# A change to a kernel

A Trainium2 kernel in raw Bass. Each change is traced through the code before it is run; then its result is given, and at the end why.

## The inputs

From the reference program:

~~~python
kernel_name = 'mk_perceiver_d4_seqx_r4_9edc8f'
~~~

The reference program's inputs, by name, type and shape:

~~~text
x: float32 [64, 32, 256]
ctx_1024: float32 [64, 257, 256]
fside_1x1xSxS2_0: float32 [1, 1, 32, 257]
mask_BxS2_ik0: int32 [64, 257]
mask_Bx1x1xS2_bf1: bool [64, 1, 1, 257]
L0_xattn_Wq_c: float32 [256, 256]
L0_xattn_bq_c: float32 [256]
L0_xattn_Wk_s: float32 [256, 256]
L0_xattn_bk_s: float32 [256]
L0_xattn_Wv_s: float32 [256, 256]
L0_xattn_bv_s: float32 [256]
L0_xattn_Wq_s: float32 [256, 256]
L0_xattn_bq_s: float32 [256]
L0_xattn_Wk_c: float32 [256, 256]
L0_xattn_bk_c: float32 [256]
L0_xattn_Wv_c: float32 [256, 256]
L0_xattn_bv_c: float32 [256]
L0_xattn_Wg: float32 [256, 512]
L0_xattn_bg: float32 [256]
L0_attn_w_q: float32 [256, 256]
L0_attn_w_k: float32 [256, 256]
L0_attn_w_v: float32 [256, 256]
L0_attn_w_o: float32 [256, 256]
L0_attn_b_o: float32 [256]
L0_ffn_ln_scale: float32 [256]
L0_ffn_ln_bias: float32 [256]
L0_ffn_attn_w: float32 [256, 256]
L0_ffn_attn_b: float32 [256]
L0_ffn_gate_w: float32 [8, 256]
L0_ffn_w1: float32 [8, 256, 1024]
L0_ffn_b1: float32 [8, 1024]
L0_ffn_w2: float32 [8, 1024, 256]
L0_ffn_b2: float32 [8, 256]
L0_ffn_next_w: float32 [256, 256]
L0_ffn_next_b: float32 [256]
L1_xattn_Wq: float32 [256, 256]
L1_xattn_bq: float32 [256]
L1_xattn_Wk: float32 [256, 256]
L1_xattn_bk: float32 [256]
L1_xattn_Wv: float32 [256, 256]
L1_xattn_bv: float32 [256]
L1_xattn_Wo: float32 [256, 256]
L1_xattn_bo: float32 [256]
L1_attn_Wq: float32 [512, 256]
L1_attn_bq: float32 [512]
L1_attn_Wk: float32 [512, 256]
L1_attn_bk: float32 [512]
L1_attn_Wv: float32 [512, 256]
L1_attn_bv: float32 [512]
L1_attn_Wo: float32 [256, 512]
L1_attn_bo: float32 [256]
L1_ffn_gamma: float32 [256]
L1_ffn_beta: float32 [256]
L1_ffn_w_q: float32 [2048, 256]
L1_ffn_keys: float32 [8, 64, 2, 128]
L1_ffn_key_in: float32 [4096, 256]
L1_ffn_key_out: float32 [4096, 256]
L2_xattn_Wq: float32 [256, 256]
L2_xattn_bq: float32 [256]
L2_xattn_Wk: float32 [256, 256]
L2_xattn_bk: float32 [256]
L2_xattn_Wv: float32 [256, 256]
L2_xattn_bv: float32 [256]
L2_xattn_Wo: float32 [256, 256]
L2_xattn_bo: float32 [256]
L2_attn_q_w: float32 [256, 256]
L2_attn_q_b: float32 [256]
L2_attn_k_w: float32 [256, 256]
L2_attn_k_b: float32 [256]
L2_attn_v_w: float32 [256, 256]
L2_attn_v_b: float32 [256]
L2_attn_o_w: float32 [256, 256]
L2_attn_o_b: float32 [256]
L2_ffn_router_w: float32 [8, 256]
L2_ffn_experts_bias: float32 [8]
L2_ffn_w1: float32 [8, 256, 512]
L2_ffn_w3: float32 [8, 256, 512]
L2_ffn_w2: float32 [8, 512, 256]
L2_ffn_sw1: float32 [1, 256, 512]
L2_ffn_sw3: float32 [1, 256, 512]
L2_ffn_sw2: float32 [1, 512, 256]
L3_xattn_Wq: float32 [256, 16, 16]
L3_xattn_Wk: float32 [256, 16, 16]
L3_xattn_Wv: float32 [256, 16, 16]
L3_xattn_Wo: float32 [16, 16, 256]
L3_attn_W_kqv: float32 [256, 768]
L3_attn_b_kqv: float32 [768]
L3_attn_W_proj: float32 [256, 256]
L3_attn_b_proj: float32 [256]
L3_attn_slopes: float32 [16]
L3_ffn_router_w: float32 [8, 256]
L3_ffn_router_bias: float32 [8]
L3_ffn_sw1: float32 [256, 512]
L3_ffn_sw3: float32 [256, 512]
L3_ffn_sw2: float32 [512, 256]
L3_ffn_ew1: float32 [8, 256, 256]
L3_ffn_ew2: float32 [8, 256, 256]
~~~

## The kernel

This version passes the check below. Parts that the changes do not touch are left out, as marked.

~~~python
from contextlib import ExitStack
import numpy as np
import concourse.bass as bass
from concourse import mybir
from concourse.alu_op_type import AluOpType as ALU
ACT = mybir.ActivationFunctionType
F32 = mybir.dt.float32
BF16 = mybir.dt.bfloat16
I32 = mybir.dt.int32
U8 = mybir.dt.uint8
U32 = mybir.dt.uint32
X = mybir.AxisListType.X
P = 128
D = 256
C = D // P
B = 64
S = 32
KEYS = 257
T = B * S
NT = T // P
BT = P // S
H = 16
HD = D // H
# ... lines 24 to 61 left out
    where, at = {}, 0
# ... lines 63 to 65 left out
    table = np.concatenate([np.asarray(a, np.float32) for a in parts.values()], axis=1)
    return np.ascontiguousarray(table), where, np.stack([lo, hi], axis=1).reshape(-1)
# ... lines 68 to 78 left out
    def table(self, name, rows=P):
        at, n = self.where[name]
        return self.const[0:rows, at:at + n]
# ... lines 82 to 100 left out
    def wait_for_pack(self, engine):
        engine.wait_ge(self.pack_loaded[self.number], 16)
def semaphores(nc, tag, names):
    return {n: nc.alloc_semaphore(f"{tag}_{n}") for n in names.split()}
LN_SEMS = "var_ready stats_ready mean_ready rstd_ready xn_ready"
def wait(engine, sem, n):
    engine.wait_ge(sem, n)
    engine.nop(nofuse=True)
def layer_norm_root(pool, nc, s, n, mean, rstd, minus_half):
    wait(pool, s["mean_ready"], n)
    nc.gpsimd.tensor_scalar(mean[:, 1:2], mean[:, 1:2], EPS, None, ALU.add).then_inc(s["var_ready"], 1)
    pool.wait_ge(s["var_ready"], n)
    nc.gpsimd.tensor_tensor(rstd, mean[:, 1:2], minus_half, ALU.pow).then_inc(s["rstd_ready"], 1)
def after(engine, sem, count, alone=False):
    if isinstance(count, int) and count < 1:
        return
    if alone:
        wait(engine, sem, count)
    else:
        engine.wait_ge(sem, count)
def staged_tiles(engine, turn, count=NT):
# ... lines 122 to 130 left out
def norm_stats(dve, nc, s, n, x_tile, stats, mean):
    nc.vector.bn_stats(stats, x_tile).then_inc(s["stats_ready"], 1)
    wait(dve, s["stats_ready"], n)
    nc.vector.bn_aggr(mean, stats).then_inc(s["mean_ready"], 1)
def normed(dve, nc, s, n, x_tile, xn, mean, rstd):
    dve.wait_ge(s["rstd_ready"], n)
    nc.vector.tensor_scalar(xn, x_tile, mean[:, 0:1], rstd, ALU.subtract, ALU.mult).then_inc(s["xn_ready"], 1)
# ... lines 138 to 140 left out
def self_attention(core, tag, rope=False, alibi=False):
    nc = core.nc
    R, HH = 4, 2
    HE = HD + 1
    QA = 2 if rope else 1
    XA = QA + 1
    with ExitStack() as ctx:
        def sb(name, shape, dt=F32):
            return ctx.enter_context(nc.sbuf_tensor(f"{tag}_{name}", shape, dt))
        def ps(name, shape):
            return ctx.enter_context(nc.psum_tensor(f"{tag}_{name}", shape, F32))
        s = semaphores(nc, tag, LN_SEMS + """ turned xnT_ready qk_ready qkr_ready v_ready
            qT_ready kraw_ready qrot_ready krot_ready k_turned kT_ready q_spread v_spread scores_ready biased_ready
            max_ready shifted_ready exp_ready inv_ready probs_turned o_ready ctx_normed ctxT_ready y_ready x_biased x_done
            cleared filled bias_1 bias_2 q_turned_1 q_turned_2""")
        pack = core.pack(tag)
        wt = {k: pack[k] for k in ("q", "k", "v", "o", "qr", "kr") if k in pack}
        cols = {k: pack[k] for k in ("bq", "bk", "bv", "bqr", "bkr") if k in pack}
# ... lines 159 to 165 stand in the diff
        probsT = sb("probsT", [P, R, BT, S])
        big, rinv = sb("big", [P, R, BT]), sb("rinv", [P, R, 4])
        mixed, ctxT = sb("mixed", [P, R, 4, HD]), sb("ctxT", [P, C, P])
        x_plus_bo = sb("x_plus_bo", [P, D])
        if rope:
            kraw, qrot, krot = sb("kraw", [P, C, P]), sb("qrot", [P, C, P]), sb("krot", [P, C, P])
        if alibi:
            slope = pack["slope"]
            bias = sb("bias", [P, R, S])
        ps_t = ps("ps_t", [P, 2, C, P])
        ps_qk = ps("ps_qk", [P, 2, C, P])
        ps_s = ps("ps_s", [P, R, 512])
        ps_o = ps("ps_o", [P, 512])[:, 0:R * 4 * HE].rearrange("p (r g e) -> p r g e", r=R, g=4)
        ps_y = ps_s[:, R - 1, P:P + D]
        if rope:
            ps_qkr = ps("ps_qkr", [P, 2, C, P])
            ps_v = ps_s[:, 0, P:P + D]
        else:
            ps_v = ps("ps_v", [P, 512])[:, 0:D]
        ps_v = ps_v.rearrange("p (b n) -> p b n", b=BT)
        scored = ps_s[:, :, 0:BT * S].rearrange("p r (b k) -> p r b k", b=BT)
        ident = core.table("ident")
        scores_read = s["biased_ready"] if alibi else s["shifted_ready"]
        block = ctx.enter_context(nc.Block())
        def all_turns(engine, turn):
# ... lines 191 to 198 left out
        def there(i, k):
            return not isinstance(i, int) or 0 <= i + k < NT
        def is_turn(i, k):
            return isinstance(i, int) and i == k
        def by_token(t):
            return t.rearrange("p c (b q) -> p (c b) q", b=BT)
        def turns(name):
            return core.table(name).unsqueeze(1).broadcast_to([P, C * BT, S])
# ... lines 207 to 214 left out
                nc.gpsimd.tensor_tensor(by_token(kraw[:]), by_token(kraw[:]), turns("cosine"), ALU.mult)
# ... lines 216 to 220 left out
                nc.gpsimd.tensor_tensor(kT[:, slot], kraw[:], krot[:], ALU.add).then_inc(s["kT_ready"], 1)
# ... lines 222 to 230 left out
                    nc.gpsimd.tensor_tensor(x_plus_bo[:], core.x[:, i, :], bo[:], ALU.add).then_inc(s["x_biased"], 1)
            all_turns(pool, turn)
        @block.tensor
        def _(pe):
# ... lines 235 to 272 left out
            def queries_and_keys(n, slot):
                after(pe, s["qT_ready"], n - 1)
                after(pe, s["kraw_ready"] if rope else s["kT_ready"], n - 1)
                pe.wait_ge(s["xnT_ready"], n)
                projections(n, slot, ps_qk, "qk", "qk_ready")
# ... lines 278 to 281 left out
            def values(n, slot):
# ... lines 283 to 286 left out
                for b in range(BT):
                    for c in range(C):
                        by_head = wt["v"][:, c, :].rearrange("p (a r h d) -> p a h r d", a=C, r=R, h=HH)
                        for g in range(4):
                            at = slice(32 * g, 32 * g + 32)
                            last = nc.tensor.matmul(ps_v[at, b, :], xnT[:, slot, c, S * b:S * b + S],
                                                    by_head[:, g // HH, g % HH], start=(c == 0), stop=(c == C - 1),
                                                    skip_group_check=True, tile_position=(0, 32 * g))
                last.then_inc(s["v_ready"], 1)
            def weighed_values(n, slot):
                after(pe, s["ctx_normed"], n - 1)
                pe.wait_ge(s["v_spread"], n)
                wait(pe, s["probs_turned"], n)
# ... lines 300 to 304 left out
                last.then_inc(s["o_ready"], 1)
            def output(i, n):
                pe.wait_ge(s["ctxT_ready"], n)
# ... lines 308 to 311 left out
                last.then_inc(s["y_ready"], 1)
            def turn(i, par):
                if is_turn(i, -XA):
                    core.wait_for_pack(pe)
                if there(i, 0):
                    scores(i + 1, par)
                if there(i, -1) or there(i, XA):
# ... lines 319 to 332 stand in the diff
        @block.scalar
        def _(act):
            def kept(dst, src, column):
                if column not in cols:
                    return nc.scalar.copy(dst, src)
# ... lines 338 to 355 stand in the diff
                else:
                    after(act, s["scores_ready"], n - 2)
# ... lines 358 to 364 stand in the diff
                nc.scalar.activation(shifted[:], shifted[:], ACT.Exp).then_inc(s["exp_ready"], 1)
            def spread_values(n, slot):
                after(act, s["o_ready"], n - 2)
                act.wait_ge(s["v_ready"], n)
                for g in range(4):
                    at = slice(32 * g, 32 * g + 32)
                    last = nc.scalar.copy(v_by_head[at, slot, :, :, g, 0:HD],
                                          ps_v[at].rearrange("p b (r d) -> p b r d", r=R))
                last.then_inc(s["v_spread"], 1)
# ... lines 374 to 380 stand in the diff
                if there(i, QA):
                    keep_queries_and_keys(i + QA + 1, (par + QA) % 2)
                if there(i, 1):
# ... lines 384 to 389 stand in the diff
        @block.vector
        def _(dve):
            def fill():
                nc.vector.memset(v_by_head[:], 0.0).then_inc(s["cleared"], 1)
                dve.wait_ge(s["cleared"], 1)
# ... lines 395 to 407 left out
            def norm_context(n):
                dve.wait_ge(s["o_ready"], n)
                nc.vector.reciprocal(rinv[:], ps_o[:, :, :, HD]).then_inc(s["inv_ready"], 1)
                after(dve, s["turned"], n + XA)
                dve.wait_ge(s["inv_ready"], n)
                nc.vector.tensor_tensor(mixed[:], ps_o[:, :, :, 0:HD], rinv[:].unsqueeze(3).broadcast_to([P, R, 4, HD]),
                                        ALU.mult).then_inc(s["ctx_normed"], 1)
            def less_maximum(n):
                dve.wait_ge(s["scores_ready"], n)
# ... lines 417 to 422 left out
                nc.vector.tensor_reduce(big[:], level, X, ALU.max).then_inc(s["max_ready"], 1)
                dve.wait_ge(s["max_ready"], n)
                nc.vector.tensor_tensor(shifted[:], level, big[:].unsqueeze(3).broadcast_to([P, R, BT, S]),
                                        ALU.subtract).then_inc(s["shifted_ready"], 1)
            def turn_probs(n):
                dve.wait_ge(s["exp_ready"], n)
                after(dve, s["o_ready"], n - 1)
                nc.vector.transpose(probsT[:].rearrange("p r b k -> p (r b k)"),
                                    shifted[:].rearrange("p r b k -> p (r b k)")).then_inc(s["probs_turned"], 1)
# ... lines 432 to 448 stand in the diff
                dve.wait_ge(s["y_ready"], n)
                dve.wait_ge(s["x_biased"], n)
                nc.vector.tensor_tensor(core.x[:, i - 1, :], ps_y, x_plus_bo[:], ALU.add).then_inc(s["x_done"], 1)
            def turn(i, par):
                if there(i, -1):
                    norm_context(i)
                if there(i, 0):
                    less_maximum(i + 1)
                if there(i, XA + 1):
# ... lines 458 to 471 stand in the diff
    nc = core.nc
    K2 = KEYS - 1
    R, HH = 4, 2
    with ExitStack() as ctx:
        def sb(name, shape, dt=F32):
            return ctx.enter_context(nc.sbuf_tensor(f"{tag}_{name}", shape, dt))
        def ps(name, shape):
            return ctx.enter_context(nc.psum_tensor(f"{tag}_{name}", shape, F32))
        s = semaphores(nc, tag, LN_SEMS + """ xn_turned xnT_ready q_ready qT_ready q_spread
# ... lines 481 to 486 left out
        pack = core.pack(tag)
        wt, wo = {k: pack[k] for k in "qkv"}, pack["o"]
        cols = {k: pack[k] for k in ("bq", "bk") if k in pack}
# ... lines 490 to 492 left out
        stats, mean, rstd = sb("stats", [P, 6]), sb("mean", [P, 2]), sb("rstd", [P, 1])
        xn, xnT, qT = sb("xn", [P, D]), sb("xnT", [P, C, P]), sb("qT", [P, C, P])
# ... lines 495 to 498 left out
        kT = sb("kT", [P, BT, C, KEYS])
        v = sb("v", [P, BT, 2, D])
        scores = sb("scores", [P, BT, R, KEYS])
        bias = sb("bias", [P, BT, KEYS]) if mask else pack["bias"]
        mask_raw = sb("mask_raw", [P, BT, KEYS], mask_type) if mask else None
        minus_big, rsum, rinv = sb("minus_big", [P, BT, R]), sb("rsum", [P, BT, R]), sb("rinv", [P, BT, R])
        big = sb("big", [P, BT, R])
        share, tail_share = sb("share", [P, 2, R, 32]), sb("tail_share", [P, 2, R, 32])
        shareT = sb("shareT", [P, 2, P])
        probsT = sb("probsT", [P, 2, 2, R, P])
        weighed = sb("weighed", [P, C, HH, S])
        oT = sb("oT", [P, C, BT, S])
        x_plus_bo = sb("x_plus_bo", [P, D])
        ps_s = ps("ps_s", [P, R, 512])
        ps_kv = ps("ps_kv", [P, 2, K2])
        ps_p = ps("ps_p", [P, R, P])
        ps_o, ps_x = ps("ps_o", [P, 512]), ps("ps_x", [P, 512])
        ps_out, ps_share, ps_kt = ps_o[:, 0:P], ps_o[:, P:2 * P], ps_o[:, 256:256 + C * B]
        ps_q, ps_y = ps_x[:, 0:D], ps_x[:, D:2 * D]
        ps_vt = ps_p[0:B].rearrange("p r k -> p (r k)")[:, 0:D]
        ident = core.table("ident")
# ... lines 520 to 592 left out
                            nc.gpsimd.tensor_tensor(x_plus_bo[:], core.x[:, i, :], rows["bo"][:], ALU.add).then_inc(
                                s["x_biased"], 1)
# ... lines 595 to 617 left out
                nc.tensor.transpose(ps_q[:, P:D], xn[:, P:D], ident).then_inc(s["xn_turned"], 1)
# ... lines 619 to 746 left out
            def keep_xnT(n):
                act.wait_ge(s["xn_turned"], n)
                nc.scalar.copy(xnT[:].rearrange("p c n -> p (c n)"), ps_q).then_inc(s["xnT_ready"], 1)
# ... lines 750 to 824 left out
        def _(dve):
# ... lines 826 to 843 left out
                    nc.vector.tensor_tensor(v_tail[:], ps_vt, rows["bv"][0:B], ALU.add).then_inc(s["tail_values"], 1)
# ... lines 845 to 866 left out
                    last = nc.vector.tensor_tensor(v[:, b], ps_kv[:], rows["bv"][:].unsqueeze(1).broadcast_to(
                        [P, 2, D]), ALU.add)
# ... lines 869 to 899 left out
                    nc.vector.tensor_tensor(core.x[:, i, :], ps_y, x_plus_bo[:], ALU.add).then_inc(s["x_done"], 1)
                else:
                    nc.vector.tensor_tensor(core.x[:, i, :], ps_y, core.x[:, i, :], ALU.add).then_inc(s["x_done"], 1)
# ... lines 903 to 932 left out
            maxima((1, 1))
            all_tiles(dve, turn)
            add_output(NT - 1, NT)
def complex_attention(core, tag):
# ... lines 937 to 1120 stand in the diff
    K2 = KEYS - 1
    scale = float(1.0 / np.sqrt(D))
    with ExitStack() as ctx:
        def sb(name, shape, dt=F32):
            return ctx.enter_context(nc.sbuf_tensor(f"{tag}_{name}", shape, dt))
        def ps(name):
            return ctx.enter_context(nc.psum_tensor(f"{tag}_{name}", [P, 512], F32))
        s = semaphores(nc, tag, LN_SEMS + """ cleared sel_loaded ctx_loaded
# ... lines 1129 to 1135 left out
        wt = core.pack(tag)
        wg = wt["Wg"]
        cols = {k: wt[k] for k in ("bq_c", "bk_c", "bk_s", "bq_s")}
        rows = {k: wt[k] for k in ("bv_c", "bv_s", "bg")}
        ctxT = sb("ctxT", [P, C, BT, KEYS])
# ... lines 1141 to 1143 left out
        stats, mean, rstd = sb("stats", [P, 6]), sb("mean", [P, 2]), sb("rstd", [P, 1])
        xn, xnT = sb("xn", [P, D]), sb("xnT", [P, C, P])
        qT, kT, v = sb("qT", [P, C, P]), sb("kT", [P, C, P]), sb("v", [P, D])
# ... lines 1147 to 1158 left out
        ps_t, ps_qk, ps_s1, ps_v, ps_f, ps_sel, ps_x, ps_y = (ps(f"bank{k}") for k in range(8))
        ident = core.table("ident")
# ... lines 1161 to 1183 left out
            def turn(i, now, ahead, ahead2):
                if ahead2:
                    layer_norm_root(pool, nc, s, i + 3, mean[:], rstd[:], core.table("minus_half"))
# ... lines 1187 to 1196 left out
            def chunk(oc):
                return slice(oc * P, oc * P + P)
# ... lines 1199 to 1219 left out
            def values(n):
                after(pe, s["s2c_kept"], n - 1)
                product(ps_v[:, 0:D], lambda c: xnT[:, c, :], lambda c: wt["Wv_c_T"][:, c, :]).then_inc(s["v_ready"], 1)
# ... lines 1223 to 1332 left out
            def keep_xnT(n):
                act.wait_ge(s["xn_turned"], n)
                nc.scalar.copy(xnT[:].rearrange("p c n -> p (c n)"), ps_t[:, 0:D]).then_inc(s["xnT_ready"], 1)
# ... lines 1336 to 1369 left out
            def keep_context(n):
                after(act, s["c2s_ready"], n - 1)
                act.wait_ge(s["pc_turned"], n)
                nc.scalar.copy(pcT[:].rearrange("p c n -> p (c n)"), ps_t[:, D:2 * D]).then_inc(s["pcT_ready"], 1)
# ... lines 1374 to 1425 left out
            def keep_context(n):
                dve.wait_ge(s["rows_loaded"], n * (16 * (BT + 1)))
                after(dve, s["pc_turned"], n - 1)
                dve.wait_ge(s["pc_ready"], n)
                nc.vector.scalar_tensor_tensor(pc[:], ctx_last[:], probs1[:, K2:KEYS], ps_f[:, 0:D], ALU.mult,
                                               ALU.add).then_inc(s["pc_kept"], 1)
# ... lines 1432 to 1438 left out
            def keep_values(n):
                after(dve, s["s2c_ready"], n - 1)
                dve.wait_ge(s["v_ready"], n)
                nc.vector.tensor_tensor(v[:], ps_v[:, 0:D], rows["bv_c"][:], ALU.add).then_inc(s["v_kept"], 1)
# ... lines 1443 to 1466 left out
                nc.vector.tensor_tensor(core.x[:, i, :], core.x[:, i, :], diff[:], ALU.add).then_inc(s["x_done"], 1)
# ... lines 1468 to 1496 left out
def fixed_experts_ffn(core, tag):
    nc = core.nc
    E, HID = 8, 4 * D
    HC = HID // P
    U = NT // E
    N = U * P
    w = "L0_ffn_"
    with ExitStack() as ctx:
        def sb(name, shape, dt=F32):
            return ctx.enter_context(nc.sbuf_tensor(f"{tag}_{name}", shape, dt))
        def ps(name, shape):
            return ctx.enter_context(nc.psum_tensor(f"{tag}_{name}", shape, F32))
# ... lines 1509 to 1511 left out
        turned = [nc.alloc_semaphore(f"{tag}_turned{u}") for u in range(U)]
# ... lines 1513 to 1516 left out
        pack = core.pack(tag)
        attn_w, next_w, next_b = pack["attn_w"], pack["next_w"], pack["next_b"]
        cols = {k: pack[k] for k in ("ln_scale", "ln_bias", "attn_b")}
        w1, w2 = sb("w1", [P, C, HID]), sb("w2", [P, HC, D])
        b1, b2 = sb("b1", [P, HC]), sb("b2", [P, C])
        stats, mean, rstd = sb("stats", [P, 2, U, 6]), sb("mean", [P, 2, U, 2]), sb("rstd", [P, 2, U])
# ... lines 1523 to 1527 left out
        ps_t, ps_a = ps("ps_t", [P, 4, P]), ps("ps_a", [P, C, N])
        ps_h = ps("ps_h", [P, HC // 2, 2, N])
        ps_e, ps_y = ps("ps_e", [P, C, N]), ps("ps_y", [P, U, D])
        ident = core.table("ident")
# ... lines 1532 to 1546 left out
            def turn(e, now, ahead, ahead2):
                if ahead2:
                    for a in range(2):
                        for u in range(U):
                            layer_norm_root(pool, nc, ln[a][u], e + 3, mean[:, a, u], rstd[:, a, u:u + 1],
                                            core.table("minus_half"))
# ... lines 1553 to 1695 left out
            def add_output(e, n):
                dve.wait_ge(s["gelu_ready"], n)
                for u in range(U):
                    last = nc.vector.tensor_tensor(core.x[:, e + E * u, :], core.x[:, e + E * u, :], y[:, u],
                                                   ALU.add)
                last.then_inc(s["x_done"], 1)
# ... lines 1702 to 1721 left out
        for slot in range(2):
# ... lines 1723 to 1725 left out
def normed_features(core, tag, xnT_all, router=None, prefetch=None):
    nc = core.nc
    E = 8
    with ExitStack() as ctx:
        def sb(name, shape, dt=F32):
            return ctx.enter_context(nc.sbuf_tensor(f"{tag}_{name}", shape, dt))
        def ps(name, shape):
            return ctx.enter_context(nc.psum_tensor(f"{tag}_{name}", shape, F32))
        s = semaphores(nc, tag, """stats_ready mean_ready var_ready rstd_ready xn_ready weights_loaded
            xn_turned xnT_ready bank_read logits_ready logits_kept""")
        stats, mean, rstd = sb("stats", [P, NT, 6]), sb("mean", [P, NT, 2]), sb("rstd", [P, NT])
        xn, xnT = sb("xn", [P, 2, D]), sb("xnT", [P, 2, C, P])
        ps_t = ps("ps_t", [P, 2, 512])[:, :, 0:C * P].rearrange("p k (c n) -> p k c n", c=C)
# ... lines 1739 to 1752 left out
        ident = core.table("ident")
# ... lines 1754 to 1766 left out
            nc.gpsimd.tensor_tensor(rstd[:], mean[:, :, 1], core.table("minus_half").broadcast_to([P, NT]),
                                    ALU.pow).then_inc(s["rstd_ready"], 1)
# ... lines 1769 to 1893 left out
def sorted_experts_ffn(core, tag, router, routed, shared, trailing, out=None):
    nc = core.nc
    E = 8
# ... lines 1897 to 1903 left out
    N = len(order)
# ... lines 1905 to 1908 left out
        def sb(name, shape, dt=F32):
            return ctx.enter_context(nc.sbuf_tensor(f"{tag}_{name}", shape, dt))
        def ps(name, shape):
            return ctx.enter_context(nc.psum_tensor(f"{tag}_{name}", shape, F32))
# ... lines 1913 to 1930 left out
        stats, mean, rstd = sb("stats", [P, NT, 6]), sb("mean", [P, NT, 2]), sb("rstd", [P, NT])
# ... lines 1932 to 1961 left out
        limit_at, slot, dump = sb("limit_at", [P, RB]), sb("slot", [P, RB]), sb("dump", [P, RB])
        filled = sb("filled", [P, RB])
        home, home_u = sb("home", [P, RB]), sb("home_u", [P, RB], U32)
        ps_x, ps_g, ps_u = ps("ps_x", [P, 2, 512]), ps("ps_g", [P, 512]), ps("ps_u", [P, 512])
# ... lines 1966 to 1968 left out
        ident = core.table("ident")
# ... lines 1970 to 2057 left out
                nc.tensor.matmul(ps_r[:, at], core.table("earlier"),
                                 chosen_in[:, tiles(g), :].rearrange("p t e -> p (t e)"), start=True, stop=False)
                last = nc.tensor.matmul(ps_r[:, at], core.table("ones"),
                                        earlier_in[:, tiles(g), :].rearrange("p t e -> p (t e)"), start=False, stop=True)
                if g == NG - 1:
                    last = nc.tensor.matmul(ps_r[:, COUNTS], core.table("ones"), earlier_in[:, NT, :], start=True,
                                            stop=True)
# ... lines 2065 to 2140 left out
            def keep_xnT(i):
                act.wait_ge(s["xn_turned"], i + 1)
                after(act, s["logits_ready"], i - 1)
                nc.scalar.copy(xsT[:, i % 2].rearrange("p c n -> p (c n)"), ps_x[:, i % 2, 0:D]).then_inc(
                    s["xnT_ready"], 1)
# ... lines 2146 to 2248 left out
                step(nc.vector.tensor_tensor_scan(ends[:], core.table("ones")[:, 0:E], blocks[:], 0.0, ALU.mult,
                                                  ALU.add), "block_ends")
# ... lines 2251 to 2336 left out
                    nc.vector.tensor_copy(y[:, i % RING, :], ps_d[:, 0:D]).then_inc(s["y_ready"], 1)
# ... lines 2338 to 2410 left out
def fold_keys(core, tag, xnT_all, w_q, keys, loaded, folded, norm_scale, norm_bias):
    nc = core.nc
    PARTS = T // 512
    with ExitStack() as ctx:
        def sb(name, shape, dt=F32):
            return ctx.enter_context(nc.sbuf_tensor(f"{tag}_{name}", shape, dt))
# ... lines 2417 to 2419 left out
        stats, mean, rstd = sb("stats", [P, C, PARTS, 6]), sb("mean", [P, C, 2]), sb("rstd", [P, C])
        shift = sb("shift", [P, C])
        ps_f = ctx.enter_context(nc.psum_tensor(f"{tag}_ps_f", [P, C, 2 * PH * NK], F32))
# ... lines 2423 to 2463 left out
def chosen_units(core, tag, xnT_all, folded, norm_scale, norm_bias):
# ... lines 2465 to 2468 left out
    JS = J // K
    W3 = 3
    with ExitStack() as ctx:
        def sb(name, shape, dt=F32):
            return ctx.enter_context(nc.sbuf_tensor(f"{tag}_{name}", shape, dt))
        def ps(name, shape):
            return ctx.enter_context(nc.psum_tensor(f"{tag}_{name}", shape, F32))
# ... lines 2476 to 2625 left out
            def exps(tile):
                act.wait_ge(s["gap_ready"], tile + 1)
                nc.scalar.activation(gap[:], gap[:], ACT.Exp).then_inc(s["exp_ready"], 1)
# ... lines 2629 to 2786 left out
PACKS = {
    "l0x": [(k, "matrix", "L0_xattn_" + k) for k in ("Wq_c_T", "Wk_c_T", "Wv_c_T", "Wk_s", "Wv_s_T", "Wq_s_T")]
    + [("Wg", "matrix", "L0_xattn_Wg_T")]
    + [(k, "column", "L0_xattn_" + k) for k in ("bq_c", "bk_c", "bk_s", "bq_s")]
    + [(k, "row", "L0_xattn_" + k) for k in ("bv_c", "bv_s", "bg")],
    "l0a": [(k, "matrix", f"L0_attn_w_{k}_T") for k in "qkvo"] + [("bo", "row", "L0_attn_b_o")],
# ... lines 2793 to 2799 stand in the diff
    + [(k + "r", "matrix", f"L2_attn_{k}_w_rot") for k in "qk"]
    + [("b" + k, "column", f"L2_attn_{k}_b") for k in "qkv"]
    + [("b" + k + "r", "column", f"L2_attn_{k}_b_rot") for k in "qk"] + [("bo", "row", "L2_attn_o_b")],
    "l3x": cross_pack("L3_xattn_", "q k v") + [("bias", "tiles", "fside")],
# ... lines 2804 to 2891 left out
def laid_out(inputs):
# ... lines 2893 to 2916 left out
    d["ctx"] = a["ctx_1024"]
    d["ctx_last_by_token"] = np.repeat(a["ctx_1024"][:, KEYS - 1], S, axis=0)
    d["ctx_sel_T"] = context[:, :, rows].reshape(D, -1)
    for n in ("Wq_c", "Wk_c", "Wv_c", "Wv_s", "Wq_s", "Wg"):
# ... lines 2921 to 2928 stand in the diff
    d["mask_bool"] = a["mask_Bx1x1xS2_bf1"].view(np.uint8).reshape(-1)
    d["fside"] = a["fside_1x1xSxS2_0"].reshape(S, KEYS)
    for n in ("L1_xattn_", "L2_xattn_"):
        for k in "qkv":
# ... lines 2933 to 2979 left out
~~~

## The check

Each version is built for the chip and then run in the instruction-level simulator with its race detector on. The run must end, and the outputs must be finite and agree with the reference within bounds. A version can fail by a data race, a semaphore race, a deadlock, NaN or inf, wrong values, a read of memory that it has not written, or a refusal by the build. The simulator fills memory that was never written with NaN and refuses most reads of bytes that still belong to an earlier tile.

## Change 1, to the kernel above

~~~diff
--- before.py
+++ after.py
@@ -159,7 +159,7 @@
         bo = pack["bo"]
         stats, mean, rstd = sb("stats", [P, 6]), sb("mean", [P, 2]), sb("rstd", [P, 1])
         xn, xnT = sb("xn", [P, D]), sb("xnT", [P, 2, C, P])
-        qT, kT = sb("qT", [P, C, P]), sb("kT", [P, 2, C, P])
+        qT, kT = sb("qT", [P, 2, C, P]), sb("kT", [P, 2, C, P])
         q_by_half = sb("q_by_half", [P, 2, C, BT, HH, S])
         v_by_head = sb("v_by_head", [P, 2, BT, R, 4, HE])
         biased, shifted = sb("biased", [P, R, BT, S]), sb("shifted", [P, R, BT, S])
@@ -319,14 +319,12 @@
                     turn_rows(i)
                 if there(i, QA):
                     queries_and_keys(i + QA + 1, (par + QA) % 2)
-                if not rope and there(i, -1):
+                if there(i, -1):
                     output(i, i)
                 if there(i, 1):
                     values(i + 2, 1 - par)
                 if rope and there(i, QA):
                     rotated(i + QA + 1, (par + QA) % 2)
-                if rope and there(i, -1):
-                    output(i, i)
                 if there(i, 0):
                     weighed_values(i + 1, par)
             all_turns(pe, turn)
@@ -338,18 +336,19 @@
                 for c in range(C):
                     last = nc.scalar.activation(dst[:, c, :], src[:, c, :], ACT.Identity, bias=cols[column][:, c:c + 1])
                 return last
+            def keep_context(i):
+                act.wait_ge(s["turned"], i + XA + 1)
+                after(act, s["y_ready"], i - 1)
+                kept(ctxT[:], ps_t[:, 1], "bv").then_inc(s["ctxT_ready"], 1)
             def keep_rows(i, par):
-                act.wait_ge(s["turned"], i + XA + 1)
-                if there(i, -1):
-                    after(act, s["y_ready"], i - 1)
-                    kept(ctxT[:], ps_t[:, 1], "bv").then_inc(s["ctxT_ready"], 1)
                 if there(i, XA):
+                    act.wait_ge(s["turned"], i + XA + 1)
                     after(act, s["v_ready"], i + XA - 1)
                     nc.scalar.copy(xnT[:, (par + XA) % 2], ps_t[:, 0]).then_inc(s["xnT_ready"], 1)
             def keep_queries_and_keys(n, slot):
                 act.wait_ge(s["qk_ready"], n)
-                after(act, s["q_spread"], n - 1)
-                kept(qT[:], ps_qk[:, 0], "bq").then_inc(s["qT_ready"], 1)
+                after(act, s["q_spread"], n - 2)
+                kept(qT[:, slot], ps_qk[:, 0], "bq").then_inc(s["qT_ready"], 1)
                 if rope:
                     after(act, s["kT_ready"], n - 1)
                     kept(kraw[:], ps_qk[:, 1], "bk").then_inc(s["kraw_ready"], 1)
@@ -358,7 +357,9 @@
                     kept(kT[:, slot], ps_qk[:, 1], "bk").then_inc(s["kT_ready"], 1)
             def keep_rotated(n):
                 act.wait_ge(s["qkr_ready"], n)
+                after(act, s["kT_ready"], n - 1)
                 kept(krot[:], ps_qkr[:, 1], "bkr").then_inc(s["krot_ready"], 1)
+                after(act, s["q_spread"], n - 1)
                 kept(qrot[:], ps_qkr[:, 0], "bqr").then_inc(s["qrot_ready"], 1)
             def exps(n):
                 act.wait_ge(s["shifted_ready"], n)
@@ -374,7 +375,9 @@
             def turn(i, par):
                 if is_turn(i, -XA):
                     core.wait_for_pack(act)
-                if there(i, -1) or there(i, XA):
+                if there(i, -1):
+                    keep_context(i)
+                if not rope:
                     keep_rows(i, par)
                 if there(i, 0):
                     exps(i + 1)
@@ -384,6 +387,8 @@
                     if is_turn(i, -1):
                         act.wait_ge(s["filled"], 1)
                     spread_values(i + 2, 1 - par)
+                if rope:
+                    keep_rows(i, par)
                 if rope and there(i, QA):
                     keep_rotated(i + QA + 1)
             all_turns(act, turn)
@@ -432,17 +437,17 @@
             def spread_queries(n, slot):
                 dve.wait_ge(s["qT_ready"], n)
                 if rope:
-                    nc.vector.tensor_tensor(by_token(qT[:]), by_token(qT[:]), turns("cosine"), ALU.mult)
+                    nc.vector.tensor_tensor(by_token(qT[:, slot]), by_token(qT[:, slot]), turns("cosine"), ALU.mult)
                     dve.wait_ge(s["qrot_ready"], n)
                     nc.vector.tensor_tensor(by_token(qrot[:]), by_token(qrot[:]), turns("sine"), ALU.mult).then_inc(
                         s["q_turned_1"], 1)
                     dve.wait_ge(s["q_turned_1"], n)
-                    nc.vector.tensor_tensor(qT[:], qT[:], qrot[:], ALU.add).then_inc(s["q_turned_2"], 1)
+                    nc.vector.tensor_tensor(qT[:, slot], qT[:, slot], qrot[:], ALU.add).then_inc(s["q_turned_2"], 1)
                     dve.wait_ge(s["q_turned_2"], n)
                 after(dve, s["scores_ready"], n - 2)
                 nc.vector.tensor_tensor(
                     q_by_half[:, slot].rearrange("p c b h q -> p (c b) h q"),
-                    by_token(qT[:]).unsqueeze(2).broadcast_to([P, C * BT, HH, S]),
+                    by_token(qT[:, slot]).unsqueeze(2).broadcast_to([P, C * BT, HH, S]),
                     core.table("half_of_feature").unsqueeze(1).unsqueeze(3).broadcast_to([P, C * BT, HH, S]),
                     ALU.mult).then_inc(s["q_spread"], 1)
             def add_output(i, n):
@@ -458,14 +463,18 @@
                     norm_stats(dve, nc, s, i + XA + 2, core.x[:, i + XA + 1, :], stats[:], mean[:])
                 if there(i, 0):
                     turn_probs(i + 1)
+                if rope and there(i, -1):
+                    add_output(i, i)
+                if rope and there(i, QA - 1):
+                    spread_queries(i + QA, (par + QA - 1) % 2)
                 if there(i, XA + 1):
                     after(dve, s["turned"], i + XA + 1)
                     normed(dve, nc, s, i + XA + 2, core.x[:, i + XA + 1, :], xn[:], mean[:], rstd[:])
                 if is_turn(i, -XA - 1):
                     fill()
-                if there(i, QA):
+                if not rope and there(i, QA):
                     spread_queries(i + QA + 1, (par + QA) % 2)
-                if there(i, -1):
+                if not rope and there(i, -1):
                     add_output(i, i)
             all_turns(dve, turn)
 def cross_attention(core, tag, mask=None, mask_type=None):
@@ -937,184 +946,240 @@
     nc = core.nc
     E = 2 * D
     CE = E // P
+    AHEAD = 3
     scale = 1.0 / np.sqrt(D)
     with ExitStack() as ctx:
         def sb(name, shape, dt=F32):
             return ctx.enter_context(nc.sbuf_tensor(f"{tag}_{name}", shape, dt))
         def ps(name, shape):
             return ctx.enter_context(nc.psum_tensor(f"{tag}_{name}", shape, F32))
-        s = semaphores(nc, tag, LN_SEMS + """ cleared xn_turned xnT_ready q_ready k_ready v_ready
-            qT_ready kT_ready v_kept scores_ready max_ready bias_ready exp_ready inv_ready probs_ready probs_turned
-            o_ready oT_ready y_ready x_biased x_done""")
+        s = semaphores(nc, tag, LN_SEMS + """ bv_spread m_ready n_ready vectors_ready output_bias_ready m_kept n_kept
+            vectors_kept output_bias xn_turned xnT_ready t_ready tT_ready z_ready z_kept scores_ready max_ready bias_ready
+            exp_ready probs_turned inv_ready y_ready x_biased x_done""")
         pack = core.pack(tag)
-        wt, wo = {k: pack[k] for k in "qkv"}, pack["o"]
-        cols, bo = {k: pack[k] for k in ("bq", "bk", "bv")}, pack["bo"]
+        wq, wk, wv, wo = (pack[k] for k in "qkvo")
+        bq, bk, bv, bo = (pack["b" + k] for k in "qkvo")
         stats, mean, rstd = sb("stats", [P, 6]), sb("mean", [P, 2]), sb("rstd", [P, 1])
-        xn, xnT = sb("xn", [P, D]), sb("xnT", [P, C, P])
-        qT, kT, v = sb("qT", [P, CE, P]), sb("kT", [P, CE, P]), sb("v", [P, E])
+        m, n_vo = sb("m", [P, C, D]), sb("n_vo", [P, C, D])
+        u, w = sb("u", [P, C]), sb("w", [P, C, S])
+        bias_product = sb("bias_product", [1, S])
+        bv_rows, output_bias = sb("bv_rows", [P, CE, P]), sb("output_bias", [P, D])
+        xn, xnT = sb("xn", [P, D]), sb("xnT", [P, 2, C, P])
+        tT, z = sb("tT", [P, C, P]), sb("z", [P, 2, D])
         big, minus_big = sb("big", [P, 1]), sb("minus_big", [P, 1])
         rsum, rinv = sb("rsum", [P, 1]), sb("rinv", [P, 1])
-        probs, probsT = sb("probs", [P, S]), sb("probsT", [P, P])
-        oT = sb("oT", [P, CE, P])
+        probs, probsT = sb("probs", [P, S]), sb("probsT", [P, S])
         x_plus_bo = sb("x_plus_bo", [P, D])
-        ps_t, ps_q, ps_k = ps("ps_t", [P, D]), ps("ps_q", [P, CE, P]), ps("ps_k", [P, CE, P])
-        ps_v, ps_s, ps_o, ps_y = ps("ps_v", [P, E]), ps("ps_s", [P, S]), ps("ps_o", [P, CE, P]), ps("ps_y", [P, D])
+        ps_t, ps_q, ps_z = ps("ps_t", [P, 512])[:, 0:D], ps("ps_q", [P, 512])[:, 0:D], ps("ps_z", [P, 512])[:, 0:D]
+        ps_q = ps_q.rearrange("p (c n) -> p c n", c=C)
+        ps_s, ps_y = ps("ps_s", [P, 512])[:, 0:S], ps("ps_y", [P, 512])[:, 0:D]
+        ps_m, ps_n, ps_b = ps("ps_m", [P, C, D]), ps("ps_n", [P, C, D]), ps("ps_b", [P, 512])
+        ps_u, ps_w = ps_b[:, 0:C], ps_b[:, C:C + C * S].rearrange("p (c n) -> p c n", c=C)
+        ps_c, ps_bo = ps_b[0:1, 128:128 + S], ps_b[:, D:2 * D]
         ident = core.table("ident")
         block = ctx.enter_context(nc.Block())
+        def all_turns(engine, turn):
+            steady = NT - 2 - AHEAD
+            for i in range(-AHEAD, 2):
+                turn(i, i % 2)
+            with engine.Fori(0, steady // 2) as g:
+                turn(g * 2 + 2, 0)
+                turn(g * 2 + 3, 1)
+            for i in range(2 + steady // 2 * 2, NT):
+                turn(i, i % 2)
+        def there(i, k):
+            return not isinstance(i, int) or 0 <= i + k < NT
+        def is_turn(i, k):
+            return isinstance(i, int) and i == k
+        def batches():
+            return [(b, slice(S * b, S * b + S)) for b in range(BT)]
         @block.sync
         def _(sp):
             core.load_packs(sp)
         @block.gpsimd
         def _(pool):
-            def turn(i, now, ahead, ahead2):
-                if ahead and not now:
-                    core.wait_for_pack(pool)
-                if ahead2:
-                    layer_norm_root(pool, nc, s, i + 3, mean[:], rstd[:], core.table("minus_half"))
-                if now:
+            def turn(i, par):
+                if there(i, 3):
+                    layer_norm_root(pool, nc, s, i + 4, mean[:], rstd[:], core.table("minus_half"))
+                if there(i, 0):
+                    if is_turn(i, 0):
+                        pool.wait_ge(s["output_bias"], 1)
                     after(pool, s["x_done"], i)
-                    nc.gpsimd.tensor_tensor(x_plus_bo[:], core.x[:, i, :], bo[:], ALU.add).then_inc(s["x_biased"], 1)
-            staged_tiles(pool, turn)
+                    nc.gpsimd.tensor_tensor(x_plus_bo[:], core.x[:, i, :], output_bias[:], ALU.add).then_inc(
+                        s["x_biased"], 1)
+            all_turns(pool, turn)
         @block.tensor
         def _(pe):
+            def over_features(dst, lhsT, rhs):
+                for e in range(CE):
+                    last = nc.tensor.matmul(dst, lhsT(e), rhs(e), start=(e == 0), stop=(e == CE - 1))
+                return last
+            def chunk(c):
+                return slice(c * P, c * P + P)
+            def products():
+                for c in range(C):
+                    last = over_features(ps_m[:, c, :], lambda e: wq[:, e, chunk(c)], lambda e: wk[:, e, :])
+                last.then_inc(s["m_ready"], 1)
+                for c in range(C):
+                    over_features(ps_u[:, c:c + 1], lambda e: wk[:, e, chunk(c)], lambda e: bq[:, e:e + 1])
+                    over_features(ps_w[:, c, :], lambda e: wq[:, e, chunk(c)],
+                                  lambda e: bk[:, e:e + 1].broadcast_to([P, S]))
+                last = over_features(ps_c, lambda e: bq[:, e:e + 1], lambda e: bk[:, e:e + 1].broadcast_to([P, S]))
+                last.then_inc(s["vectors_ready"], 1)
+                for c in range(C):
+                    last = over_features(ps_n[:, c, :], lambda e: wv[:, e, chunk(c)], lambda e: wo[:, e, :])
+                last.then_inc(s["n_ready"], 1)
+            def output_bias_product():
+                pe.wait_ge(s["bv_spread"], 1)
+                pe.wait_ge(s["vectors_kept"], 2)
+                over_features(ps_bo, lambda e: bv_rows[:, e, :], lambda e: wo[:, e, :]).then_inc(
+                    s["output_bias_ready"], 1)
             def turn_xn(n):
                 after(pe, s["xnT_ready"], n - 1)
                 pe.wait_ge(s["xn_ready"], n)
                 for c in range(C):
-                    last = nc.tensor.transpose(ps_t[:, c * P:c * P + P], xn[:, c * P:c * P + P], ident)
+                    last = nc.tensor.transpose(ps_t[:, chunk(c)], xn[:, chunk(c)], ident)
                 last.then_inc(s["xn_turned"], 1)
-            def queries_and_keys(n):
+            def projections(n, slot):
                 pe.wait_ge(s["xnT_ready"], n)
-                for k, dst in (("q", ps_q), ("k", ps_k)):
-                    after(pe, s[k + "T_ready"], n - 1)
-                    for oc in range(CE):
-                        for c in range(C):
-                            last = nc.tensor.matmul(dst[:, oc, :], wt[k][:, c, oc * P:oc * P + P], xnT[:, c, :],
-                                                    start=(c == 0), stop=(c == C - 1))
-                    last.then_inc(s[k + "_ready"], 1)
-            def values(n):
-                after(pe, s["v_kept"], n - 1)
-                for c in range(C):
-                    last = nc.tensor.matmul(ps_v[:], xnT[:, c, :], wt["v"][:, c, :], start=(c == 0), stop=(c == C - 1))
-                last.then_inc(s["v_ready"], 1)
-            def scores(n):
+                after(pe, s["tT_ready"], n - 1)
+                for oc in range(C):
+                    for c in range(C):
+                        last = nc.tensor.matmul(ps_q[:, oc, :], m[:, c, chunk(oc)], xnT[:, slot, c, :],
+                                                start=(c == 0), stop=(c == C - 1))
+                last.then_inc(s["t_ready"], 1)
+                after(pe, s["z_kept"], n - 1)
+                for c in range(C):
+                    last = nc.tensor.matmul(ps_z, xnT[:, slot, c, :], n_vo[:, c, :], start=(c == 0), stop=(c == C - 1))
+                last.then_inc(s["z_ready"], 1)
+            def scores(n, slot):
                 after(pe, s["exp_ready"], n - 1)
-                pe.wait_ge(s["qT_ready"], n)
-                wait(pe, s["kT_ready"], n)
-                for b in range(BT):
-                    at = slice(S * b, S * b + S)
-                    for c in range(CE):
-                        last = nc.tensor.matmul(ps_s[at, :], qT[:, c, at], kT[:, c, at],
-                                                start=(c == 0), stop=(c == CE - 1))
+                pe.wait_ge(s["tT_ready"], n)
+                nc.tensor.matmul(ps_s, core.table("ones")[0:1, :], bias_product[:], start=True, stop=False,
+                                 skip_group_check=True)
+                for c in range(C):
+                    for b, at in batches():
+                        nc.tensor.matmul(ps_s[at, :], xnT[:, slot, c, at], w[:, c, :], start=False, stop=False,
+                                         skip_group_check=True, tile_position=(0, S * b))
+                for c in range(C):
+                    for b, at in batches():
+                        last = nc.tensor.matmul(ps_s[at, :], tT[:, c, at], xnT[:, slot, c, at], start=False,
+                                                stop=(c == C - 1), skip_group_check=True, tile_position=(0, S * b))
                 last.then_inc(s["scores_ready"], 1)
-            def weighed_values(n):
-                pe.wait_ge(s["v_kept"], n)
-                pe.wait_ge(s["probs_turned"], n)
-                after(pe, s["oT_ready"], n - 1)
-                for c in range(CE):
-                    last = nc.tensor.matmul(ps_o[:, c, :], v[:, c * P:c * P + P], probsT[:], start=True, stop=True)
-                last.then_inc(s["o_ready"], 1)
-            def output(n):
+            def weighed_rows(n, slot):
                 after(pe, s["x_done"], n - 1)
-                pe.wait_ge(s["oT_ready"], n)
-                for c in range(CE):
-                    last = nc.tensor.matmul(ps_y[:], oT[:, c, :], wo[:, c, :], start=(c == 0), stop=(c == CE - 1))
+                pe.wait_ge(s["z_kept"], n)
+                wait(pe, s["probs_turned"], n)
+                for b, at in batches():
+                    last = nc.tensor.matmul(ps_y[at, :], probsT[at, :], z[at, slot, :], start=True, stop=True,
+                                            tile_position=(S * b, S * b))
                 last.then_inc(s["y_ready"], 1)
-            def turn(i, now, ahead, ahead2):
-                if ahead and not now:
+            def turn(i, par):
+                if is_turn(i, -AHEAD):
                     core.wait_for_pack(pe)
-                if now:
-                    scores(i + 1)
-                if ahead:
-                    queries_and_keys(i + 2)
-                if now:
-                    weighed_values(i + 1)
-                if ahead:
-                    values(i + 2)
-                if ahead2:
+                    products()
+                if there(i, 0):
+                    scores(i + 1, par)
+                if there(i, 2):
                     turn_xn(i + 3)
-                if now:
-                    output(i + 1)
-            staged_tiles(pe, turn)
+                if is_turn(i, -2):
+                    output_bias_product()
+                if there(i, 1):
+                    if is_turn(i, -1):
+                        pe.wait_ge(s["m_kept"], 1)
+                        pe.wait_ge(s["n_kept"], 1)
+                    projections(i + 2, 1 - par)
+                if there(i, 0):
+                    weighed_rows(i + 1, par)
+            all_turns(pe, turn)
         @block.scalar
         def _(act):
-            def keep_xnT(n):
-                after(act, s["v_ready"], n - 1)
+            def keep_products():
+                act.wait_ge(s["m_ready"], 1)
+                nc.scalar.copy(m[:], ps_m[:]).then_inc(s["m_kept"], 1)
+                act.wait_ge(s["vectors_ready"], 1)
+                nc.scalar.copy(u[:], ps_u).then_inc(s["vectors_kept"], 1)
+            def keep_xnT(n, slot):
+                after(act, s["scores_ready"], n - 2)
                 act.wait_ge(s["xn_turned"], n)
-                nc.scalar.copy(xnT[:].rearrange("p c n -> p (c n)"), ps_t[:]).then_inc(s["xnT_ready"], 1)
-            def keep_queries_and_keys(n):
+                nc.scalar.copy(xnT[:, slot].rearrange("p c n -> p (c n)"), ps_t).then_inc(s["xnT_ready"], 1)
+            def exps(n):
+                after(act, s["inv_ready"], n - 1)
+                act.wait_ge(s["bias_ready"], n)
+                nc.scalar.activation(probs[:], ps_s, ACT.Exp, bias=minus_big[:], scale=float(scale),
+                                     accum_out=rsum[:]).then_inc(s["exp_ready"], 1)
+            def keep_t(n):
                 after(act, s["scores_ready"], n - 1)
-                for k, dst, src in (("q", qT, ps_q), ("k", kT, ps_k)):
-                    act.wait_ge(s[k + "_ready"], n)
-                    for c in range(CE):
-                        last = nc.scalar.activation(dst[:, c, :], src[:, c, :], ACT.Identity,
-                                                    bias=cols["b" + k][:, c:c + 1])
-                    last.then_inc(s[k + "T_ready"], 1)
-            def exps(n):
-                act.wait_ge(s["bias_ready"], n)
-                nc.scalar.activation(probs[:], ps_s[:], ACT.Exp, bias=minus_big[:], scale=float(scale),
-                                     accum_out=rsum[:]).then_inc(s["exp_ready"], 1)
-            def keep_context(n):
-                after(act, s["y_ready"], n - 1)
-                act.wait_ge(s["o_ready"], n)
-                for c in range(CE):
-                    last = nc.scalar.activation(oT[:, c, :], ps_o[:, c, :], ACT.Identity, bias=cols["bv"][:, c:c + 1])
-                last.then_inc(s["oT_ready"], 1)
-            def turn(i, now, ahead, ahead2):
-                if ahead and not now:
+                act.wait_ge(s["t_ready"], n)
+                for c in range(C):
+                    last = nc.scalar.activation(tT[:, c, :], ps_q[:, c, :], ACT.Identity, bias=u[:, c:c + 1])
+                last.then_inc(s["tT_ready"], 1)
+            def keep_z(n, slot):
+                after(act, s["y_ready"], n - 2)
+                act.wait_ge(s["z_ready"], n)
+                nc.scalar.copy(z[:, slot, :], ps_z).then_inc(s["z_kept"], 1)
+            def turn(i, par):
+                if is_turn(i, -AHEAD):
                     core.wait_for_pack(act)
-                if now:
+                    keep_products()
+                if there(i, 2):
+                    keep_xnT(i + 3, par)
+                if there(i, 0):
                     exps(i + 1)
-                if ahead:
-                    keep_queries_and_keys(i + 2)
-                if now:
-                    keep_context(i + 1)
-                if ahead2:
-                    keep_xnT(i + 3)
-            staged_tiles(act, turn)
+                if there(i, 1):
+                    keep_t(i + 2)
+                    keep_z(i + 2, 1 - par)
+            all_turns(act, turn)
         @block.vector
         def _(dve):
-            nc.vector.memset(probsT[:], 0.0).then_inc(s["cleared"], 1)
-            dve.wait_ge(s["cleared"], 1)
+            def spread_bv():
+                nc.vector.tensor_copy(bv_rows[:], bv.unsqueeze(2).broadcast_to([P, CE, P])).then_inc(s["bv_spread"], 1)
+            def keep_products():
+                dve.wait_ge(s["vectors_ready"], 1)
+                nc.vector.tensor_copy(bias_product[:], ps_c)
+                nc.vector.tensor_copy(w[:], ps_w).then_inc(s["vectors_kept"], 1)
+                dve.wait_ge(s["n_ready"], 1)
+                nc.vector.tensor_copy(n_vo[:], ps_n[:]).then_inc(s["n_kept"], 1)
+            def keep_output_bias():
+                dve.wait_ge(s["output_bias_ready"], 1)
+                nc.vector.tensor_tensor(output_bias[:], ps_bo, bo, ALU.add).then_inc(s["output_bias"], 1)
             def maxima(n):
                 dve.wait_ge(s["scores_ready"], n)
-                nc.vector.tensor_reduce(big[:], ps_s[:], X, ALU.max, negate=True).then_inc(s["max_ready"], 1)
+                nc.vector.tensor_reduce(big[:], ps_s, X, ALU.max, negate=True).then_inc(s["max_ready"], 1)
                 dve.wait_ge(s["max_ready"], n)
                 nc.vector.tensor_scalar(minus_big[:], big[:], float(scale), None, ALU.mult).then_inc(s["bias_ready"], 1)
-            def probabilities(n):
+            def turn_probs(n):
                 dve.wait_ge(s["exp_ready"], n)
+                after(dve, s["y_ready"], n - 1)
+                nc.vector.transpose(probsT[:], probs[:]).then_inc(s["probs_turned"], 1)
+                after(dve, s["x_done"], n - 1)
                 nc.vector.reciprocal(rinv[:], rsum[:]).then_inc(s["inv_ready"], 1)
-                dve.wait_ge(s["inv_ready"], n)
-                nc.vector.tensor_scalar(probs[:], probs[:], rinv[:], None, ALU.mult).then_inc(s["probs_ready"], 1)
-                dve.wait_ge(s["probs_ready"], n)
-                after(dve, s["o_ready"], n - 1)
-                for b in range(BT):
-                    at = slice(S * b, S * b + S)
-                    last = nc.vector.transpose(probsT[at, at], probs[at, :])
-                last.then_inc(s["probs_turned"], 1)
-            def keep_values(n):
-                dve.wait_ge(s["v_ready"], n)
-                after(dve, s["o_ready"], n - 1)
-                nc.vector.tensor_copy(v[:], ps_v[:]).then_inc(s["v_kept"], 1)
             def add_output(i, n):
                 dve.wait_ge(s["y_ready"], n)
                 dve.wait_ge(s["x_biased"], n)
-                nc.vector.tensor_tensor(core.x[:, i, :], ps_y[:], x_plus_bo[:], ALU.add).then_inc(s["x_done"], 1)
-            def turn(i, now, ahead, ahead2):
-                if now:
+                dve.wait_ge(s["inv_ready"], n)
+                nc.vector.scalar_tensor_tensor(core.x[:, i, :], ps_y, rinv[:], x_plus_bo[:], ALU.mult,
+                                               ALU.add).then_inc(s["x_done"], 1)
+            def turn(i, par):
+                if there(i, 0):
                     maxima(i + 1)
-                if ahead2:
-                    norm_stats(dve, nc, s, i + 3, core.x[:, i + 2, :], stats[:], mean[:])
-                if now:
-                    probabilities(i + 1)
-                if ahead2:
-                    after(dve, s["xn_turned"], i + 2)
-                    normed(dve, nc, s, i + 3, core.x[:, i + 2, :], xn[:], mean[:], rstd[:])
-                if ahead:
-                    keep_values(i + 2)
-                if now:
+                if there(i, 3):
+                    norm_stats(dve, nc, s, i + 4, core.x[:, i + 3, :], stats[:], mean[:])
+                if there(i, 0):
+                    turn_probs(i + 1)
+                if there(i, 3):
+                    after(dve, s["xn_turned"], i + 3)
+                    normed(dve, nc, s, i + 4, core.x[:, i + 3, :], xn[:], mean[:], rstd[:])
+                if is_turn(i, -AHEAD):
+                    core.wait_for_pack(dve)
+                    spread_bv()
+                if is_turn(i, -2):
+                    keep_products()
+                if is_turn(i, -1):
+                    keep_output_bias()
+                if there(i, 0):
                     add_output(i, i + 1)
-            staged_tiles(dve, turn)
+            all_turns(dve, turn)
 SEL = 2 * S
 def gated_cross_attention(core, tag):
     nc = core.nc
@@ -2793,7 +2858,7 @@
     "l0f": [(k, "matrix", f"L0_ffn_{k}_T") for k in ("attn_w", "next_w")]
     + [(k, "column", "L0_ffn_" + k) for k in ("ln_scale", "ln_bias", "attn_b")] + [("next_b", "row", "L0_ffn_next_b")],
     "l1x": cross_pack("L1_xattn_"),
-    "l1a": [(k, "matrix", f"L1_attn_W{k}_T") for k in "qkvo"]
+    "l1a": [(k, "matrix", f"L1_attn_W{k}") for k in "qkv"] + [("o", "matrix", "L1_attn_Wo_T")]
     + [("b" + k, "column", "L1_attn_b" + k) for k in "qkv"] + [("bo", "row", "L1_attn_bo")],
     "l2x": cross_pack("L2_xattn_"),
     "l2a": [(k, "matrix", f"L2_attn_{k}_w_T") for k in "qkvo"]
@@ -2921,8 +2986,7 @@
         d[f"L0_xattn_{n}_T"] = a["L0_xattn_" + n].T
     for n in ("Wk_s", "bv_c", "bv_s", "bg"):
         d["L0_xattn_" + n] = a["L0_xattn_" + n]
-    for n in ("Wq", "Wk", "Wv", "Wo"):
-        d[f"L1_attn_{n}_T"] = a["L1_attn_" + n].T
+    d["L1_attn_Wo_T"] = a["L1_attn_Wo"].T
     d["L1_attn_bo"] = a["L1_attn_bo"]
     d["ctx_tail"] = context[:, :, KEYS - 1]
     d["mask_int"] = a["mask_BxS2_ik0"].reshape(-1)
~~~

### Trace

1. The diff, hunk by hunk.
- 159: `qT` becomes `[P, 2, C, P]`, two slots.
- 319: PE issues `output` before `values` in both modes.
- 338: `keep_context` is split from `keep_rows`; the `qT` write waits `q_spread` n-2 and uses `slot`.
- 358: `keep_rotated` gains waits on `kT_ready` n-1 and `q_spread` n-1.
- 374, 384: with rope, ScalarE's `keep_rows` moves behind `spread_values`.
- 432: `spread_queries` uses `qT[:, slot]`.
- 458: with rope, `add_output` and `spread_queries` (one turn later) move ahead of `normed`.
- 937: `complex_attention` is rewritten around products `m`, `n_vo`, `u`, `w`, `bias_product`, `output_bias`; eight PSUM tensors, `ps_b` cut into four views; new semaphores.
- 2793, 2921: the `l1a` pack takes untransposed Wq, Wk, Wv; three `_T` entries go.

2. Rope order, QA=2, XA=3. Does the moved `keep_rows` close a cycle? PE turn i: `turn_rows(i)`, `queries_and_keys(i+3)` waits `xnT_ready` i+3, `output(i)` waits `ctxT_ready` i, `values(i+2)`, `rotated(i+3)`. `xnT_ready` i+3 comes from `keep_rows(i-1)`, one ScalarE turn earlier. `keep_context(i)` opens ScalarE turn i and needs `turned` i+4 and `y_ready` i-1, both from earlier PE work. `keep_rows(i)` needs `v_ready` i+2 from the same PE turn, which of ScalarE's turn i depends only on `keep_context(i)`. `keep_rotated(i+3)` waits `q_spread` i+2; VectorE's `spread_queries(i+2)` in turn i needs `qrot_ready` i+2 from ScalarE turn i-1. `add_output(i)` needs `y_ready` i, then `normed` needs `turned` i+4. All point backward. No cycle.

3. Slots. `qT` number n=i+3 is written to slot `(par+2)%2` = i%2. VectorE reads number i+2 in slot `(par+1)%2`; its writer ran in turn i-1 with slot (i-1)%2, the same. The rewrite two later waits `q_spread` n-2. The single `qrot` is guarded by the new `q_spread` n-1 wait, `krot` by `kT_ready` n-1. The last number: i=14 gives `spread_queries(16)`, so all 16 tiles are spread.

4. `ps_t` in `self_attention`: `[P, 2, C, P]` is 512 fp32, one bank. With rope, `keep_rows(i)` now reads `ps_t[:, 0]` late in the turn. Is PE's `turn_rows(i+1)` held until `xnT_ready` i+4? The earlier `queries_and_keys(i+3)` wait covers only i+3. The body of `turn_rows` is left out, so this stays undecided.

5. Shapes and space in `complex_attention`. E=512, CE=4, C=2. PSUM: `ps_t`, `ps_q`, `ps_z`, `ps_s`, `ps_y`, `ps_m`, `ps_n`, `ps_b`, 512 fp32 each, 8 banks exactly. In `ps_b`: `ps_u` columns 0:2, `ps_w` 2:66, `ps_c` 128:160 on partition 0, `ps_bo` 256:512. SBUF drops three `[P, CE, P]` tensors and `v`, and adds about the same.

6. Accumulation in `ps_b`. Groups run one after another: `ps_u` c=0, `ps_w` c=0, `ps_u` c=1, `ps_w` c=1, `ps_c`. The Trainium skill page "PSUM — Partial Sum Buffer" states that a first matmul clears written-bits over the bank, not data, so finished groups keep their values. In `scores`, the first matmul writes all 128 partitions with `start=True`, and the later ones add per quadrant.

7. Algebra. (q·k) = xq·M·xk + xq·(Wqᵀbk) + (Wkᵀbq)·xk + bq·bk, matching `m`, `w`, `u` added in `keep_t`, and `bias_product`. `projections` gives tT[j, tok] = Σ m[i, j] xn[tok, i], correct. Softmax rows sum to one, so bv·Wo folds into `output_bias`. `probsT` is a 32×32 block transpose of `[128, 32]`, one batch per block, and `rinv` is applied in `add_output` per query partition.

8. Readers of `ps_b`: can ScalarE and VectorE be in the bank together? ScalarE at i=-3: `act.wait_ge(s["vectors_ready"], 1)`, then `nc.scalar.copy(u[:], ps_u)`. VectorE at i=-2: `dve.wait_ge(s["vectors_ready"], 1)`, then `tensor_copy(bias_product[:], ps_c)` and `tensor_copy(w[:], ps_w)`. Both wait the same value. Is VectorE held behind the `u` copy by another chain? In turn -2, ahead of `keep_products`, stands `after(dve, s["xn_turned"], i + 3)`, i.e. `xn_turned` ≥ 1. That is PE's `turn_xn(1)` in turn -2, whose `after(pe, s["xnT_ready"], 0)` is skipped; it needs only `xn_ready` 1. So it orders VectorE behind `products()` but behind nothing on ScalarE. The `rstd_ready` wait comes from GpSimd, which waits only on VectorE. In the other direction ScalarE's copy waits on nothing VectorE increments. `vectors_kept` is awaited only by PE. `ps_u` and `ps_w` both span partitions 0 to 127 of one bank. The same PSUM page states that two engines in one bank and quadrant collide even when both read and the columns are disjoint. The two accesses are unordered: a bank conflict. In time the `u` copy probably ends first, since the `ps_n` matmuls lie between, but no semaphore states it.

9. `vectors_kept` ≥ 2 needs both increments, so `output_bias_product` writes `ps_bo` after the `u` and `w` copies. The `ps_c` copy carries no increment of its own and rests on the following VectorE copy. `keep_output_bias` waits `output_bias_ready`, which follows both. `scores(1)` reads `w` and `bias_product` behind that PE wait; `keep_t(1)` reads `u` after `t_ready` 1, whose matmuls are issued behind the same wait.

10. Steady loop. `steady` = 11, so turns -3..1, 2..11 in the loop, 12..15 static; loop reach 11+3=14 < 16. `xnT` number n sits in slot (n-3)%2; `projections(i+2, 1-par)` and `scores(i+1, par)` agree. Its rewrite waits `scores_ready` n-2; the `z` matmul of n-2 was issued before those scores, and matmuls complete in order per the Trainium skill page "TensorE: Matmul & The Clock Gate". `probs` and `rsum`: `exps(n)` waits `inv_ready` n-1, raised by the reciprocal issued after the transpose. `minus_big` for n+1 follows `scores_ready` n+1, behind `exp_ready` n. `probsT` waits `y_ready` n-1, `ps_y` and `rinv` wait `x_done` n-1, `z` waits `y_ready` n-2. `ps_s` is read by VectorE before `bias_ready` and by ScalarE after it.

11. Cycle test in PE turn i: `turn_xn(i+3)` needs `xnT_ready` i+2 (ScalarE turn i-1). `keep_xnT(i+3)` needs `scores_ready` i+1 and `xn_turned` i+3, both early in PE turn i. `weighed_rows(i+1)` needs `probs_turned` i+1, behind `exps(i+1)`, which follows `keep_xnT`. The chain resolves.

12. Names. The pack now asks for `L1_attn_Wq`, `Wk`, `Wv` while only `L1_attn_Wo_T` is set in the printed lines; the lines that would supply raw names are left out. The moving operand `bk[:, e:e + 1].broadcast_to([P, S])` has step 0; the Trainium skill does not say whether that is refused.

13. Weighing. Slots, counts and algebra hold. The one fault shown by printed lines is step 8, met in the prologue of `complex_attention`: ScalarE's read of `ps_u` and VectorE's reads of `ps_c` and `ps_w` share a bank with no ordering edge, on every schedule. Step 4 could add a conflict of the same kind; step 12 leaves a smaller chance of refusal. The forecast is a data race by PSUM bank conflict.

Verdict before the run: it fails with a data race (chance of passing: 36 in 100).

### Result

The version failed with a data race.

~~~text
PsumBankConflict: PSUM bank conflict (core 0): DVE READ(l1a_ps_b) and the earlier Activation READ(l1a_ps_b) both use PSUM bank 7, partitions 0-31, and nothing orders them: the earlier instruction is Activation instruction #1116 and engine DVE is only synchronized with Activation instructions through #1114.
Prior Instruction I-5335 : ACT TensorCopy wait:S[l1a_vectors_ready]>=1 out=[dt.float32@l1a_u_set:[[2, 128], [1, 2]]] in=[dt.float32@l1a_ps_b_set:[[512, 128], [1, 2]]]  update:S[l1a_vectors_kept]++1
Current Instruction I-5471 : DVE TensorCopy wait:S[l1a_vectors_ready]>=1 out=[dt.float32@l1a_bias_product_set:[[32, 1], [1, 32]]] in=[dt.float32@l1a_ps_b_set+128:[[512, 1], [1, 32]]] 
~~~

## Trying a fix

Step 8 found this: ACT #1116 (I-5335) copies `ps_u` and DVE I-5471 copies `ps_c` from bank 7 behind the same `vectors_ready` count, while DVE knows ACT only through #1114. VectorE must wait for `vectors_kept` 1, raised by ScalarE's copy.

~~~diff
--- before.py
+++ after.py
@@ -1136,5 +1136,5 @@
                 nc.vector.tensor_copy(bv_rows[:], bv.unsqueeze(2).broadcast_to([P, CE, P])).then_inc(s["bv_spread"], 1)
             def keep_products():
-                dve.wait_ge(s["vectors_ready"], 1)
+                dve.wait_ge(s["vectors_kept"], 1)
                 nc.vector.tensor_copy(bias_product[:], ps_c)
                 nc.vector.tensor_copy(w[:], ps_w).then_inc(s["vectors_kept"], 1)
~~~

ScalarE's `u` copy alone can supply the first `vectors_kept` count, because VectorE's increment follows its own wait; that copy also follows `vectors_ready`, so the matmul edge remains. ScalarE waits on nothing from VectorE there, so no cycle opens, and PE still gets 2. The remaining risk is a hidden second fault: the rope order of `l2a`, whose `turn_rows`, `output` and `values` bodies are partly left out, comes after this point. That risk is moderate. Chance of passing: 69 in 100.

The patched version passed the check.

The pass confirms that the `vectors_kept` wait closes the reported pair, covers the `w` copy behind it, and that the second fault feared in `l2a` did not show; the patched version was not run on a chip. It is a cure: one edge replaces the old wait and implies `vectors_ready`. It gives up any overlap of VectorE's three copies in `keep_products` with ScalarE's `m` and `u` copies.

## Why change 1 failed

The Trainium skill page "PSUM — Partial Sum Buffer" decides the case: two engines may not be in one bank and quadrant together, even when both read disjoint columns. Before the change, ScalarE and VectorE read different PSUM tensors in `complex_attention`, apart from `ps_s`, whose two readers `bias_ready` ordered. On a chip, the page reports status 1004 and wrong data if such reads overlap. The `ps_n` matmuls likely separated them in time.

The trace in hindsight. Step 8 decided it, naming the reported pair and the missing ScalarE-to-VectorE edge. Step 5's "adds about the same" is off but does not bear on the verdict: the printed shapes add about 2,900 fp32 per partition against about 2,100 dropped, and the patched version builds with them.

Step 4 rested on the left-out body of `turn_rows`, step 12 on left-out pack names and on the step-0 operand `bk[:, e:e + 1].broadcast_to([P, S])`. The patched version keeps all those lines, so the checker finds no `ps_t` conflict, the names resolve and the build accepts the operand. The pass also agrees with the algebra of step 7 and the counts of steps 10 and 11.

The `ps_w` copy named in step 8 was equally unordered; the message reports the `ps_c` copy, issued before it. Step 9's count of 2 still holds, since both increments of `vectors_kept` remain.

To carry over. When several engines use one PSUM bank, through one view or several, list every engine that reads or writes it and find a semaphore chain between each pair of accesses by different engines that share a quadrant. Two readers that wait on the same producer semaphore are not ordered with each other by that wait.
